# A change to a kernel

A Trainium2 kernel in raw Bass. Each change is traced through the code before it is run; then its result is given, and at the end why.

## The inputs

From the reference program:

~~~python
kernel_name = 'mk_conv_preact_d2_conv_nchw64_r2_425499'
~~~

The reference program's inputs, by name, type and shape:

~~~text
x: float32 [16, 32, 128, 128]
L0_conv_att_w1: float32 [17, 32]
L0_conv_bn_gamma: float32 [17]
L0_conv_bn_beta: float32 [17]
L0_conv_att_w2: float32 [4, 17]
L0_conv_weight: float32 [4, 32, 1, 3, 3]
L0_conv_conv1_w: float32 [32, 32]
L0_conv_conv1_b: float32 [32]
L1_conv_w_hidden: float32 [192, 32]
L1_conv_w_dw: float32 [192, 1, 3, 3]
L1_conv_norm_w: float32 [64]
L1_conv_norm_b: float32 [64]
L1_conv_w_out: float32 [32, 64]
~~~

## The kernel

This version passes the check below. Parts that the changes do not touch are left out, as marked.

~~~python
from contextlib import ExitStack
from itertools import islice
import numpy as np
import concourse.bass as bass
from concourse import mybir
EPS = 1e-5
TEMPERATURE = 30.0
X_SCALE = 256.0
TINY = 1e-30
TABLES = {"tables": (("identity", 128), ("inverse", 128), ("w_out", 64)),
          "weights": (("quarter_mean", 128), ("eye", 32), ("w1", 128), ("w2", 4), ("dyn_w", 36), ("conv1", 32),
                      ("conv1_b", 1), ("gamma", 1), ("beta", 1), ("hidden_qk", 32), ("dw_qk", 9), ("hidden_v", 32),
                      ("dw_v", 9), ("norm_w", 1), ("norm_b", 1))}
def constants():
    p = np.arange(128)
    same_channel = (p[:, None] % 32 == p[None, :] % 32).astype(np.float32)
    out = {"identity": np.eye(128, dtype=np.float32), "quarter_mean": same_channel / 4}
    out["eye"] = np.tile(np.eye(32, dtype=np.float32), (4, 1))
    u, v = np.meshgrid(np.arange(8), np.arange(8), indexing="ij")
    u, v = u.ravel(), v.ravel()
    spectra = np.zeros((9, 3, 64, 10, 10), np.float64)
    for dy in range(3):
# ... lines 23 to 29 left out
    row, tap = np.divmod(np.arange(72), 9)
# ... lines 31 to 34 left out
    out["inverse"] = np.tile(both, (2, 1)).astype(np.float32)
    return out
def build(nc, t, out):
    f32, f16 = mybir.dt.float32, mybir.dt.float16
    ALU, ACT, X_AXIS = mybir.AluOpType, mybir.ActivationFunctionType, mybir.AxisListType.X
    x = t["x"]
    NB, C, H, W = x.shape
    PIX = H * W
    Q = 4
    QPIX = PIX // Q
    NCH = QPIX // 512
    WP = W + 2
    HALF = H // 2 + 2
    BAND = H // Q + 2
    WIN = 100
    LAST = 2 * NB - 1
    def dram(name, shape, dt):
        return nc.dram_tensor(name, shape, dt, kind="Internal").ap()
# ... lines 53 to 55 left out
    with ctx:
        def sb(name, cols, dt=f32, rows=128):
            return ctx.enter_context(nc.sbuf_tensor(name, [rows, cols], dt))[:, :]
        banks = [ctx.enter_context(nc.psum_tensor(f"bank{i}", [128, 512], f32))[:, :] for i in range(8)]
        def semaphore(name):
            return ctx.enter_context(nc.semaphore(name))
        def positive(value):
            return not isinstance(value, int) or value > 0
        s_small_in = semaphore("small_in")
        s_x_in = [semaphore(f"x_in{s}") for s in range(3)]
        s_x2_out = [semaphore(f"x2_out{s}") for s in range(3)]
        s_pads_stored = semaphore("pads_stored")
        s_xn_out = semaphore("xn_out")
        s_transforms_in = semaphore("transforms_in")
        s_xs_in = [semaphore(f"xs_in{s}") for s in range(2)]
        s_res_in = semaphore("res_in")
        s_out_stored = semaphore("out_stored")
        s_x_edges = semaphore("x_edges")
        s_pads_zero = semaphore("pads_zero")
        s_pool_consts = semaphore("pool_consts")
        s_win_room = semaphore("win_room")
        s_prep = semaphore("prep")
        s_prep_qk = semaphore("prep_qk")
        s_prep_v = semaphore("prep_v")
        s_qk_t = semaphore("qk_t")
        s_v_t = semaphore("v_t")
        s_hidden_hi = semaphore("hidden_hi")
        s_v_hi = semaphore("v_hi")
        s_low_qk = semaphore("low_qk")
        s_low_parts = semaphore("low_parts")
        s_taps_mm = semaphore("taps_mm")
        s_taps = semaphore("taps")
        s_g_mm = semaphore("g_mm")
        s_g_ready = semaphore("g_ready")
        s_st = {k: semaphore(f"st{k}") for k in (1, 2)}
        s_mv = semaphore("mv")
        s_mean_mm = semaphore("mean_mm")
        s_dev = semaphore("dev")
        s_dev_sq = semaphore("dev_sq")
        s_varq = semaphore("varq")
        s_var_mm = semaphore("var_mm")
        s_ve = semaphore("ve")
        s_rstd = semaphore("rstd")
        s_neg_mean = semaphore("neg_mean")
        s_centred = semaphore("centred")
        s_halo_zero = semaphore("halo_zero")
        s_shift1 = semaphore("shift1")
        s_quarter_xn = semaphore("quarter_xn")
        s_pooled_mm = semaphore("pooled_mm")
        s_pooled = semaphore("pooled")
        s_hid_mm = semaphore("hid_mm")
        s_hid = semaphore("hid")
        s_hid_relu = semaphore("hid_relu")
        s_logit_mm = semaphore("logit_mm")
        s_neg_max = semaphore("neg_max")
        s_neg_max_t = semaphore("neg_max_t")
        s_gate_exp = semaphore("gate_exp")
        s_gate_den = semaphore("gate_den")
        s_gate = semaphore("gate")
        s_chan_scale = semaphore("chan_scale")
        s_exps = semaphore("exps")
        s_exp_inv = semaphore("exp_inv")
        s_att = semaphore("att")
        s_att_mm = semaphore("att_mm")
        s_att_all = semaphore("att_all")
        s_agg = semaphore("agg")
        s_taps_w = semaphore("taps_w")
        s_conv_w = semaphore("conv_w")
        s_conv_mm = semaphore("conv_mm")
        s_x2_ready = semaphore("x2_ready")
        s_scale2 = semaphore("scale2")
        s_shift2 = semaphore("shift2")
        s_xh_ready = semaphore("xh_ready")
        s_x2n_ready = semaphore("x2n_ready")
        s_xl_ready = semaphore("xl_ready")
        s_win_ready = semaphore("win_ready")
        s_hidden_mm = semaphore("hidden_mm")
        s_h_ready = semaphore("h_ready")
        s_q_mm = semaphore("q_mm")
        s_q_copied = semaphore("q_copied")
        s_k_mm = semaphore("k_mm")
        s_prod_ready = semaphore("prod_ready")
        s_inverse_mm = semaphore("inverse_mm")
        s_y_ready = semaphore("y_ready")
        s_pixel_stats = semaphore("pixel_stats")
        s_pixel_mean = semaphore("pixel_mean")
        s_y_centred = semaphore("y_centred")
        s_var_eps = semaphore("var_eps")
        s_root = semaphore("root")
        s_y_norm = semaphore("y_norm")
        s_turned = semaphore("turned")
        s_t_copied = semaphore("t_copied")
        s_v_mm = semaphore("v_mm")
        s_gated = semaphore("gated")
        s_project_mm = semaphore("project_mm")
        s_res_done = semaphore("res_done")
        def at(ap, offset, *dims):
            return bass.AP(tensor=ap.tensor, offset=ap.offset + offset, ap=[ap.ap[0]] + [list(d) for d in dims])
        v_banks = [banks[3], banks[5], banks[7]]
        k_banks = [banks[2], banks[3], banks[4]]
        i_banks = [banks[5], banks[7]]
        taps_banks = [banks[5], banks[6]]
        WORDS = 53200
        arena = sb("arena", WORDS)
        top = [0]
        def take(cols, dt=f32):
            words = cols if dt == f32 else (cols + 1) // 2
            a = arena[:, top[0]:top[0] + words]
            top[0] += words
            assert top[0] <= WORDS, top[0]
            return a if dt == f32 else a.bitcast(dt)
        def take_tables(name):
            pack, first = take(t[name].shape[1]), 0
            for n, cols in TABLES[name]:
                small[n] = pack[:, first:first + cols]
                first += cols
            return pack
# ... lines 173 to 190 left out
        ones_row = take(128)
        conv_w = [take(9 * 32) for _ in range(2)]
        st1, st2 = take(6 * NCH), take(6 * NCH)
        tiny |= {n: take(c) for n, c in (
            ("mv", 4), ("mean", 2), ("dev", 2), ("dev_sq", 2), ("varq", 2), ("ve", 2), ("rstds", 2), ("neg_mean", 1),
            ("x2_bias0", 1), ("x2_bias1", 1), ("shift1", 1), ("scale2", 1), ("shift2", 1),
# ... lines 197 to 201 left out
        top[0] = phases
        hwin = take(128 * 128)
        Y = take(64 * 64)
        q_sb = [take(512) for _ in range(2)]
        prod = [take(1024) for _ in range(4)]
        gated = [take(512) for _ in range(2)]
        res = take(2048)
        xs_1, xs_0 = [take(HALF * WP, f16) for _ in range(2)]
        xs = [xs_0, xs_1]
        assert stage1_end <= top[0] - (HALF * WP + 1) // 2
        G_q = take(64 * 64)
        G_k = take(64 * 128)
        win = [take(1632, f16) for _ in range(2)]
        block = ctx.enter_context(nc.Block())
        def image(b):
            return b if 0 <= b < NB else None
        def psum_of(t, r):
            return banks[r] if t == 0 else banks[(4, 5, 6, 0)[r]]
        PIECES = ((0, 0), (0, 1), (0, 2), (0, 3), (1, 3), (1, 0), (1, 1), (1, 2))
        def columns(k):
            t, r = PIECES[k]
            return slice(1024 * r + 512 * t, 1024 * r + 512 * t + 512)
        @block.sync
        def _(sp):
            def load_x(b, quarters):
                flat = x[b].rearrange("c h w -> c (h w)")
                for q in quarters:
                    first, last = max(q * (H // Q) - 1, 0), min((q + 1) * (H // Q) + 1, H)
                    at_row = first - (q * (H // Q) - 1)
                    sp.dma_start(xq[b % 3][32 * q:32 * q + 32, at_row * W:(at_row + last - first) * W],
                                 flat[:, first * W:last * W]).then_inc(s_x_in[b % 3], 16)
            def store_x2(b):
                rows = x2_d[b].rearrange("ch (r c e) -> ch r c e", r=4, c=4)
                for c in range(4):
                    sp.dma_start(rows[:, :, c, :], x2[b % 3][32 * c:32 * c + 32, :].rearrange("p (r e) -> p r e", r=4)).then_inc(
                        s_x2_out[b % 3], 16)
            def store_xn(b):
                for part, buf in ((0, xh), (1, xl)):
                    rows = xn_d[b, part, :, 1:H + 1, :].rearrange("ch (r c y) w -> ch r c (y w)", r=4, c=4)
                    for c in range(4):
                        sp.dma_start(rows[:, :, c, :], buf[32 * c:32 * c + 32, :].rearrange("p (r e) -> p r e", r=4)).then_inc(
                            s_xn_out, 16)
            def load_transforms():
                for buf, name in ((spectra, "spectra"), (row_mask, "row_mask"), (tap_rows, "tap_rows")):
                    rows, cols = t[name].shape
                    sp.dma_start(buf[0:rows, 0:cols], t[name]).then_inc(s_transforms_in, 16)
            def load_xs(b, half):
                for g in range(4):
                    src = xn_d[b, g % 2, :, half * (H // 2):half * (H // 2) + HALF, :].rearrange("c h w -> c (h w)")
                    sp.dma_start(xs[half][32 * g:32 * g + 32, :], src).then_inc(s_xs_in[half], 16)
# ... lines 252 to 260 left out
            for b in range(-1, NB + 2):
# ... lines 262 to 274 left out
                if b == NB - 3:
                    sp.wait_ge(s_xn_out, 128 * (older + 1))
                    sp.wait_ge(s_pads_stored, 32)
                    load_xs(0, 0)
            def image_rows(base, b, half, jr, s):
                first = (half * 8 + 2 * s + jr) * 8 * W
                return base[b, :, half * (PIX // 2):(half + 1) * (PIX // 2)].rearrange(
                    "c (l r) -> c l r", l=2)[:, :, first - half * (PIX // 2):first - half * (PIX // 2) + 8 * W]
            def load_res(b, half):
                for jr in range(2):
                    for s in range(2):
                        p0 = 64 * jr + 32 * s
                        sp.dma_start(res[p0:p0 + 32, :].rearrange("p (l r) -> p l r", l=2),
                                     image_rows(x2_d, b, half, jr, s)).then_inc(s_res_in, 16)
            def store_res(b, half):
                for jr in range(2):
                    for s in range(2):
                        p0 = 64 * jr + 32 * s
                        sp.dma_start(image_rows(out.rearrange("b c h w -> b c (h w)"), b, half, jr, s),
                                     res[p0:p0 + 32, :].rearrange("p (l r) -> p l r", l=2)).then_inc(s_out_stored, 16)
            sp.wait_ge(s_xn_out, 128 * NB)
            load_xs(0, 1)
            load_res(0, 0)
            def unit_dma(u, prev, here, nxt):
                sp.wait_ge(s_v_mm, 8 * u)
                if nxt is not None:
                    load_xs(*nxt)
                sp.wait_ge(s_res_done, 4 * u)
                store_res(*prev)
                sp.wait_ge(s_out_stored, 64 * u)
                if here is not None:
                    load_res(*here)
# ... lines 307 to 313 left out
        def _(pool):
            pool.memset(powers, -0.5).then_inc(s_pool_consts, 1)
            pool.memset(ones_row, 1.0).then_inc(s_pool_consts, 1)
            for s in range(3):
                pool.memset(xq[s][0:32, 0:W], 0.0).then_inc(s_x_edges, 1)
                pool.wait_ge(s_x_edges, 2 * s + 1)
                pool.memset(xq[s][96:128, (BAND - 1) * W:BAND * W], 0.0).then_inc(s_x_edges, 1)
                pool.wait_ge(s_x_edges, 2 * s + 2)
            pool.wait_ge(s_prep_v, 1)
            pool.memset(xh.bitcast(f32), 0.0).then_inc(s_pads_zero, 1)
            pool.memset(xl.bitcast(f32), 0.0).then_inc(s_pads_zero, 1)
            for s in range(2):
                pool.memset(win[s][:, 16 * WIN:1632].bitcast(f32), 0.0).then_inc(s_win_room, 1)
            pool.wait_ge(s_pool_consts, 2)
            pool.wait_ge(s_pads_zero, 2)
            pool.wait_ge(s_win_room, 2)
            for b in range(-1, NB + 1):
                pool.wait_ge(s_ve, b + 2)
                pool.tensor_tensor(tiny["rstds"], tiny["ve"], powers[:, 0:2], ALU.pow).then_inc(s_rstd, 1)
                pool.wait_ge(s_rstd, b + 2)
                if b + 1 < NB:
                    pool.wait_ge(s_centred, 4 * (b + 1) + 1)
                    pool.memset(xq[(b + 1) % 3][0:32, 0:W], 0.0).then_inc(s_halo_zero, 1)
                    pool.wait_ge(s_halo_zero, 2 * (b + 1) + 1)
                    pool.wait_ge(s_centred, 4 * (b + 1) + 4)
                    pool.memset(xq[(b + 1) % 3][96:128, (BAND - 1) * W:BAND * W], 0.0).then_inc(s_halo_zero, 1)
                    pool.wait_ge(s_halo_zero, 2 * (b + 2))
            def roots(u):
                for p in range(8):
                    pool.wait_ge(s_var_eps, 8 * u + p + 1)
                    slot = slice(8 * (p % 4), 8 * (p % 4) + 8)
                    pool.tensor_tensor(tiny["rstd"][:, slot], tiny["var_eps"][:, slot], powers, ALU.pow).then_inc(s_root, 1)
                    pool.wait_ge(s_root, 8 * u + p + 1)
            for u in range(2 * NB):
                roots(u)
        @block.tensor
        def _(pe):
# ... lines 351 to 388 left out
            TAPS = ((0, 1), (0, 0), (0, 2), (1, 0), (1, 2), (2, 0), (2, 2), (1, 1), (2, 1))
# ... lines 390 to 411 left out
            def transform_step(step):
                for m in range(24 * step // 18, 24 * (step + 1) // 18):
                    if m % 16 == 0:
                        pe.wait_ge(s_taps, m // 16 + 1)
                    if m > 3:
                        pe.wait_ge(s_g_ready, m - 3)
                    pe.matmul(banks[m % 4], spectra[0:96, 128 * m:128 * m + 128], taps[m // 16][0:96, :],
                              start=True, stop=True).then_inc(s_g_mm, 1)
# ... lines 420 to 431 left out
            def hidden_group(u, g, ring):
                if g % 4 == 0:
                    pe.wait_ge(s_win_ready, 8 * u + g // 4 + 1)
                if g < 2 and positive(8 * u):
                    pe.wait_ge(s_q_copied, 8 * u)
                if ring == 4 and g == 1:
                    pe.wait_ge(s_x2_ready, NCH * NB)
                if positive(32 * u + g + 1 - ring):
                    pe.wait_ge(s_h_ready, 32 * u + g + 1 - ring)
                w = win[g // 4 % 2]
                for i in range(4):
                    first = (4 * (g % 4) + i) * WIN
                    for low, high in ((0, 64), (64, WIN)):
                        mm = pe.matmul(banks[g % ring][low:high, 128 * i:128 * i + 128], w[:, first + low:first + high], hidden_w,
                                       start=True, stop=True)
                mm.then_inc(s_hidden_mm, 1)
            def v_chunk(u, half, k, jr, groups, between, before_last=None):
                chunk = 2 * k + jr
                if chunk == 0:
                    pe.wait_ge(s_prod_ready, 16 * u + 14)
                if chunk in (1, 2):
                    pe.wait_ge(s_y_ready, 8 * (u + 1) - 2 + chunk)
                if chunk > 2:
                    pe.wait_ge(s_gated, 8 * u + chunk - 2)
                for tap in range(9):
                    if tap == 8 and before_last is not None:
                        before_last()
                    dy, dx = tap // 3, tap % 3
                    for s in range(2):
                        row = 8 * (2 * s + jr) + dy
                        mm = pe.matmul(v_banks[chunk % 3][64 * s:64 * s + 64, :], v_w[:, 64 * tap:64 * tap + 64],
                                       at(xs[half], row * WP + 32 * k + dx, [32 * WP, 2], [WP, 8], [1, 32]),
                                       start=tap == 0, stop=tap == 8)
                    if (tap + 1) * groups // 9 > tap * groups // 9:
                        between()
                mm.then_inc(s_v_mm, 1)
            def turn(u, k, jr):
                pe.wait_ge(s_y_norm, 8 * u + 2 * k + jr + 1)
                if k + jr > 0:
                    pe.wait_ge(s_t_copied, 8 * u + 2 * k + jr)
                for i in range(4):
                    tr = pe.transpose(t_bank[:, 128 * i:128 * i + 128],
                                      at(Y, 8 * k + 4 * jr + i, [32, 128]), ident)
                tr.then_inc(s_turned, 1)
            def project(u, k):
                if k > 0:
                    pe.wait_ge(s_res_done, 4 * u + k)
                for jr in range(2):
                    pe.wait_ge(s_gated, 8 * u + 2 * k + jr + 1)
                    mm = pe.matmul(f_bank[64 * jr:64 * jr + 64, :], small["w_out"], gated[jr], start=True, stop=True)
                mm.then_inc(s_project_mm, 1)
            def front(u, half, tail):
                groups = iter(range(32 if u is not None else 0))
                def hidden(n=1):
                    for g in islice(groups, n):
                        hidden_group(u, g, 4 if tail is None else 3)
                if tail is None:
                    hidden(8)
                    beside(NB, 5)
                    hidden(8)
                    beside(NB, 7)
                    hidden(16)
                    return
                v_half = 1 - half
                hidden(2)
                for k in range(4):
                    v_chunk(tail, v_half, k, 1, (4, 5, 4, 3)[k], hidden)
                    if k > 0:
                        project(tail, k - 1)
                    turn(tail, k, 0)
                    if k < 3:
                        v_chunk(tail, v_half, k + 1, 0, (5, 5, 4)[k], hidden)
                    if k < 3 or u is None:
                        turn(tail, k, 1)
            def spectral(u, half, tail):
                def q_octet(m):
                    if positive(8 * u + m - 1):
                        pe.wait_ge(s_q_copied, 8 * u + m - 1)
                    for pair in range(4):
                        for par in range(2):
                            ch = 8 * m + 2 * pair + par
                            mm = pe.matmul(banks[m % 2][64 * par:64 * par + 64, 128 * pair:128 * pair + 128],
                                           G_q[0:WIN, 64 * ch:64 * ch + 64], hwin[0:WIN, 128 * ch:128 * ch + 128], start=True, stop=True)
                    mm.then_inc(s_q_mm, 1)
                def k_quad(n, octet=None):
                    if positive(16 * u + n - 2):
                        pe.wait_ge(s_prod_ready, 16 * u + n - 2)
                    if n == 1 and tail is not None:
                        pe.wait_ge(s_gated, 8 * u - 1)
                    if n == 2 and tail is not None:
                        pe.wait_ge(s_t_copied, 8 * u)
                    for pair in range(2):
                        for part in range(2):
                            if octet is not None and pair == 1 and part == 1:
                                inverse_inputs(octet)
                            for par in range(2):
                                ch = 4 * n + 2 * pair + par
                                mm = pe.matmul(k_banks[n % 3][64 * par:64 * par + 64, 256 * part + 128 * pair:256 * part + 128 * pair + 128],
                                               G_k[0:WIN, 128 * ch + 64 * part:128 * ch + 64 * part + 64],
                                               hwin[0:WIN, 128 * (64 + ch):128 * (64 + ch) + 128], start=True, stop=True)
                    mm.then_inc(s_k_mm, 1)
                def inverse_inputs(m):
                    pe.wait_ge(s_prod_ready, 16 * u + 2 * m + 2)
                    if positive(8 * u + m - 1):
                        pe.wait_ge(s_y_ready, 8 * u + m - 1)
                    if m == 1 and tail is not None:
                        pe.wait_ge(s_gated, 8 * u)
                def inverse_octet(m):
                    for part in range(2):
                        for par in range(2):
                            for lam in range(2):
                                mm = pe.matmul(i_banks[par][64 * lam:64 * lam + 64, 256 * (m % 2):256 * (m % 2) + 256],
                                               small["inverse"][64 * par:64 * par + 64, 64 * part:64 * part + 64],
                                               at(prod[m % 4][64 * par:64 * par + 64, :], 256 * part + 64 * lam, [512, 2], [128, 2], [1, 64]),
                                               start=part == 0, stop=part == 1)
                    mm.then_inc(s_inverse_mm, 1)
                pe.wait_ge(s_h_ready, 32 * (u + 1))
                q_octet(0)
                if tail is not None:
                    turn(tail, 3, 1)
                for m in range(8):
                    if m < 7:
                        q_octet(m + 1)
                    if m in (2, 4, 6):
                        k_quad(2 * m, m - 1)
                        inverse_octet(m - 2)
                        inverse_octet(m - 1)
                    else:
                        k_quad(2 * m)
                    k_quad(2 * m + 1)
                    if m == 0 and tail is not None:
                        project(tail, 3)
                v_chunk(u, half, 0, 0, 0, None, lambda: inverse_inputs(7))
                inverse_octet(6)
                inverse_octet(7)
            front(0, 0, None)
            spectral(0, 0, None)
            for b in range(NB - 1):
                for half in (1, 0):
# ... lines 571 to 578 left out
        def _(act):
# ... lines 580 to 586 left out
            def evacuate(b, k):
                if k == 0 and b > 2:
                    act.wait_ge(s_xl_ready, 4 * (b - 2))
                t, r = PIECES[k]
                act.wait_ge(s_conv_mm, NCH * b + (r + 1 if t == 0 else 8))
                act.activation(x2[b % 3][:, columns(k)], psum_of(t, r), ACT.Identity, bias=tiny[f"x2_bias{b % 2}"]).then_inc(s_x2_ready, 1)
            def centre_x(b, i):
                if b is not None:
                    act.wait_ge(s_neg_mean, b + 1)
                    piece = xq[b % 3][:, (0, 9, 17, 25)[i] * W:(9, 17, 25, 34)[i] * W]
                    act.activation(piece, piece, ACT.Identity, bias=tiny["neg_mean"]).then_inc(s_centred, 1)
            def norm(b, i):
                if b is not None:
                    act.wait_ge(s_shift2, b + 1)
                    act.wait_ge(s_x2_out[b % 3], 64 * (b // 3 + 1))
                    piece = x2[b % 3][:, QPIX // 2 * i:QPIX // 2 * (i + 1)]
                    act.activation(piece, piece, ACT.Identity, bias=tiny["shift2"], scale=tiny["scale2"]).then_inc(s_x2n_ready, 1)
            def high(b, i):
                if b is not None:
                    rows = slice(16 * i, 16 * i + 16)
                    act.wait_ge(s_x2n_ready, 2 * b + 1 + i)
                    if b == 0:
                        act.wait_ge(s_pads_stored, 32)
                    if b > 0:
                        act.wait_ge(s_xn_out, 128 * b)
                    act.activation(xh.rearrange("p (h w) -> p h w", w=WP)[:, rows, 1:W + 1],
                                   x2[b % 3].rearrange("p (h w) -> p h w", w=W)[:, rows, :], ACT.Copy).then_inc(s_xh_ready, 1)
            def gate_exp(b):
                if b is not None:
                    act.wait_ge(s_pooled, b + 1)
                    act.activation(tiny["gate_exp"], tiny["pooled"], ACT.Exp, scale=-1.0).then_inc(s_gate_exp, 1)
            def attention_exps(b):
                if b is not None:
                    act.wait_ge(s_neg_max_t, b + 1)
                    act.activation(tiny["exps"][0:1, :], stats_psum[0:1, 8:12], ACT.Exp, scale=1.0 / TEMPERATURE,
                                   bias=tiny["neg_max_t"][0:1, :], accum_out=tiny["exp_sum"][0:1, :]).then_inc(s_exps, 1)
            k_rows = G_k.rearrange("p (c m) -> p c m", m=128)
            q_rows = G_q.rearrange("p (c m) -> p c m", m=64)
            def transforms(first, last):
                for i in range(first, last):
                    act.wait_ge(s_g_mm, i + 1)
                    dst = k_rows[:, :, 8 * i:8 * i + 8] if i < 16 else q_rows[:, :, 8 * i - 128:8 * i - 120]
                    act.activation(dst, banks[i % 4].rearrange("p (m c) -> p c m", m=8), ACT.Copy).then_inc(s_g_ready, 1)
# ... lines 630 to 657 left out
            def windows_out(u, g, ring):
                pr, k = g // 4, g % 4
                first = 64 * (pr // 4) + 32 * (pr // 2 % 2) + 8 * k + 4 * (pr % 2)
                act.wait_ge(s_hidden_mm, 32 * u + g + 1)
                act.activation(h_rows[0:WIN, :, first:first + 4],
                               banks[g % ring][0:WIN, :].rearrange("p (i c) -> p c i", i=4), ACT.Copy).then_inc(s_h_ready, 1)
            def turned_out(u, k, jr):
                act.wait_ge(s_turned, 8 * u + 2 * k + jr + 1)
                if k > 0:
                    act.wait_ge(s_project_mm, 4 * u + k)
                for lam in range(2):
                    ins = act.activation(at(gated[jr], 256 * lam, [32, 8], [8, 4], [1, 8]),
                                         at(banks[4], 64 * lam, [8, 8], [128, 4], [1, 8]), ACT.Identity,
                                         bias=tiny["v_shift"], scale=tiny["v_scale"])
                ins.then_inc(s_t_copied, 1)
            def front(u, tail):
                groups = iter(range(32 if u is not None else 0))
                def some(n):
                    for g in islice(groups, n):
                        windows_out(u, g, 4 if tail is None else 3)
                if tail is None:
                    some(8)
                    high(NB - 2, 0)
                    high(NB - 2, 1)
                    some(8)
                    norm(NB - 1, 0)
                    norm(NB - 1, 1)
                    some(16)
                    high(NB - 1, 0)
                    high(NB - 1, 1)
                    act.wait_ge(s_xl_ready, 4 * NB)
                    return
                for p, groups_before in enumerate((6, 5, 5, 5, 4, 4, 3)):
                    some(groups_before)
                    turned_out(tail, p // 2, p % 2)
                if u is None:
                    turned_out(tail, 3, 1)
            def spectral(u, tail):
                if tail is not None:
                    turned_out(tail, 3, 1)
                for m in range(8):
                    act.wait_ge(s_q_mm, 8 * u + m + 1)
                    if positive(16 * u + 2 * m - 2):
                        act.wait_ge(s_prod_ready, 16 * u + 2 * m - 2)
                    act.activation(q_sb[m % 2], banks[m % 2], ACT.Copy).then_inc(s_q_copied, 1)
                    if m % 2 == 1 and m >= 3:
                        inverse_out(u, m // 2 - 1)
                inverse_out(u, 3)
            def inverse_out(u, e):
                act.wait_ge(s_inverse_mm, 8 * u + 2 * e + 2)
                for par in range(2):
                    act.activation(Y_out[:, 16 * e + par:16 * e + 16:2, :, :],
                                   i_banks[par].rearrange("p (c s j) -> p c s j", s=2, j=32), ACT.Copy).then_inc(s_y_ready, 1)
            front(0, None)
            spectral(0, None)
# ... lines 713 to 722 left out
        def _(dve):
            T = tiny
# ... lines 725 to 767 left out
            def low_v():
                dve.wait_ge(s_v_hi, 1)
                dve.tensor_tensor(v_w[64:128, 0:512], banks[7][64:128, :], v_w[64:128, 0:512], ALU.subtract)
                dve.tensor_tensor(v_w[64:128, 512:576], banks[0][64:128, 0:64], v_w[64:128, 512:576], ALU.subtract).then_inc(s_low_parts, 1)
            def mask_taps(i):
                dve.wait_ge(s_taps_mm, i + 1)
                dve.tensor_tensor(taps[i][0:96, :], taps_banks[i][0:96, :], row_mask[0:96, :], ALU.mult).then_inc(s_taps, 1)
            stats_bank = banks[7]
            def first_stats(b, pieces):
                if b is not None:
                    dve.wait_ge(s_x_in[b % 3], 64 * (b // 3 + 1))
                    for k in pieces:
                        dve.bn_stats(st1[:, 6 * k:6 * k + 6], xq[b % 3][:, W + 512 * k:W + 512 * k + 512]).then_inc(s_st[1], 1)
            def second_stats(b, pieces):
                if b is not None:
                    for k in pieces:
                        dve.wait_ge(s_x2_ready, NCH * b + k + 1)
                        dve.bn_stats(st2[:, 6 * k:6 * k + 6], x2[b % 3][:, columns(k)]).then_inc(s_st[2], 1)
            def low(b, i):
                if b is not None:
                    dve.wait_ge(s_xh_ready, 2 * b + 1 + i // 2)
                    rows = slice(8 * i, 8 * i + 8)
                    padded = lambda a: a.rearrange("p (h w) -> p h w", w=WP)[:, rows, 1:W + 1]
                    dve.tensor_tensor(padded(xl), x2[b % 3].rearrange("p (h w) -> p h w", w=W)[:, rows, :], padded(xh),
                                      ALU.subtract).then_inc(s_xl_ready, 1)
            def aggregate(turn, prev, after):
                if prev is not None:
                    dve.wait_ge(s_st[2], NCH * (prev + 1))
                    last = dve.bn_aggr(T["mv"][:, 0:2], st2)
                if after is not None:
                    dve.wait_ge(s_st[1], NCH * (after + 1))
                    last = dve.bn_aggr(T["mv"][:, 2:4], st1)
                last.then_inc(s_mv, 1)
                dve.wait_ge(s_mv, turn)
            def quarter_variance(turn, after):
                dve.wait_ge(s_mean_mm, turn)
                if after is not None:
                    dve.tensor_scalar(T["neg_mean"], stats_bank[:, 1:2], -1.0, None, ALU.mult).then_inc(s_neg_mean, 1)
                    dve.tensor_tensor(T[f"x2_bias{after % 2}"], small["conv1_b"], stats_bank[:, 1:2], ALU.add)
                dve.tensor_copy(T["mean"], stats_bank[:, 0:2])
                dve.tensor_tensor(T["dev"], T["mv"][:, 0:4:2], stats_bank[:, 0:2], ALU.subtract).then_inc(s_dev, 1)
                dve.wait_ge(s_dev, turn)
                dve.tensor_tensor(T["dev_sq"], T["dev"], T["dev"], ALU.mult).then_inc(s_dev_sq, 1)
                dve.wait_ge(s_dev_sq, turn)
                dve.tensor_tensor(T["varq"], T["dev_sq"], T["mv"][:, 1:4:2], ALU.add).then_inc(s_varq, 1)
            def variance_eps(turn):
                dve.wait_ge(s_var_mm, turn)
                dve.tensor_scalar(T["ve"], stats_bank[:, 2:4], EPS, None, ALU.add).then_inc(s_ve, 1)
            def shifts(turn, prev, after):
                dve.wait_ge(s_rstd, turn)
                if prev is not None:
                    dve.tensor_scalar(T["scale2"], T["rstds"][:, 0:1], X_SCALE, None, ALU.mult).then_inc(s_scale2, 1)
                    dve.wait_ge(s_scale2, prev + 1)
                    dve.scalar_tensor_tensor(T["shift2"], T["mean"][:, 0:1], -1.0, T["scale2"], ALU.mult, ALU.mult).then_inc(s_shift2, 1)
                if after is not None:
                    dve.scalar_tensor_tensor(T["shift1"], T["mean"][:, 1:2], -1.0, T["rstds"][:, 1:2], ALU.mult, ALU.mult).then_inc(s_shift1, 1)
                    dve.wait_ge(s_shift1, after + 1)
                    dve.scalar_tensor_tensor(T["quarter_xn"], T["mv"][:, 2:3], T["rstds"][:, 1:2], T["shift1"], ALU.mult,
                                             ALU.add).then_inc(s_quarter_xn, 1)
            def pooled(b):
                if b is not None:
                    dve.wait_ge(s_pooled_mm, b + 1)
                    dve.tensor_copy(T["pooled"], stats_bank[:, 4:5]).then_inc(s_pooled, 1)
            def hidden_layer(b):
                if b is not None:
                    dve.wait_ge(s_hid_mm, b + 1)
                    dve.tensor_scalar(T["hid"], stats_bank[:, 5:6], T["gammas"], small["beta"], ALU.mult, ALU.add).then_inc(s_hid, 1)
                    dve.wait_ge(s_hid, b + 1)
                    dve.tensor_scalar(T["hid_relu"], T["hid"], 0.0, None, ALU.max).then_inc(s_hid_relu, 1)
            def channel_scale(b):
                if b is not None:
                    dve.wait_ge(s_gate_exp, b + 1)
                    dve.tensor_scalar(T["gate_den"], T["gate_exp"], 1.0, None, ALU.add).then_inc(s_gate_den, 1)
                    dve.wait_ge(s_gate_den, b + 1)
                    dve.reciprocal(T["gate"], T["gate_den"]).then_inc(s_gate, 1)
                    dve.wait_ge(s_gate, b + 1)
                    dve.tensor_scalar(T["chan_scale"], T["gate"], T["rstds"][:, 1:2], None, ALU.mult).then_inc(s_chan_scale, 1)
            def logit_max(b):
                if b is not None:
                    dve.wait_ge(s_logit_mm, b + 1)
                    dve.tensor_reduce(T["neg_max"][0:1, :], stats_bank[0:1, 8:12], X_AXIS, ALU.max, negate=True).then_inc(s_neg_max, 1)
                    dve.wait_ge(s_neg_max, b + 1)
                    dve.tensor_scalar(T["neg_max_t"][0:1, :], T["neg_max"][0:1, :], 1.0 / TEMPERATURE, None, ALU.mult).then_inc(s_neg_max_t, 1)
            def attention(b):
                if b is not None:
                    dve.wait_ge(s_exps, b + 1)
                    dve.reciprocal(T["exp_inv"][0:1, :], T["exp_sum"][0:1, :]).then_inc(s_exp_inv, 1)
                    dve.wait_ge(s_exp_inv, b + 1)
                    dve.tensor_scalar(T["att"][0:1, :], T["exps"][0:1, :], T["exp_inv"][0:1, :], None, ALU.mult).then_inc(s_att, 1)
# ... lines 857 to 905 left out
            Y4 = Y.rearrange("p (s c j) -> p s c j", s=2, j=32)
            over = lambda a: a.rearrange("p (s j) -> p s j", s=2).unsqueeze(2).broadcast_to([128, 2, 64, 4])
            def window(u, half, r, b=None):
                if positive(32 * u + 4 * (r - 1)):
                    dve.wait_ge(s_hidden_mm, 32 * u + 4 * (r - 1))
                if r == 0:
                    dve.wait_ge(s_xs_in[half], 64 * (b + 1))
                dve.tensor_copy(win[r % 2][:, 0:16 * WIN].rearrange("p (j y x) -> p j y x", y=10, x=10),
                                     at(xs[half], 8 * r * WP, [8, 16], [WP, 10], [1, 10])).then_inc(s_win_ready, 1)
            def pixel_stats(u, p):
                if p == 0:
                    dve.wait_ge(s_y_ready, 8 * (u + 1))
                for s in range(2):
                    for j in range(0, 4, 2):
                        first = 24 * (p % 4) + 12 * s + 3 * j
                        ins = dve.bn_stats(T["pixel_stats"][:, first:first + 6], at(Y, 2048 * s + 4 * p + j, [32, 64], [1, 2]))
                ins.then_inc(s_pixel_stats, 1)
            def variance(u, p):
                dve.wait_ge(s_pixel_stats, 8 * u + p + 1)
                slot = slice(8 * (p % 4), 8 * (p % 4) + 8)
                dve.tensor_scalar(T["var_eps"][:, slot], at(T["pixel_stats"], 24 * (p % 4) + 2, [3, 8]), 1.0 / 64, EPS, ALU.mult,
                                  ALU.add).then_inc(s_var_eps, 1)
                dve.tensor_copy(T["pixel_mean"][:, slot], at(T["pixel_stats"], 24 * (p % 4) + 1, [3, 8])).then_inc(s_pixel_mean, 1)
            def centre(u, p):
                piece = Y4[:, :, :, 4 * p:4 * p + 4]
                dve.wait_ge(s_pixel_mean, 8 * u + p + 1)
                dve.tensor_tensor(piece, piece, over(T["pixel_mean"][:, 8 * (p % 4):8 * (p % 4) + 8]), ALU.subtract).then_inc(s_y_centred, 1)
            def scale(u, p):
                piece = Y4[:, :, :, 4 * p:4 * p + 4]
                dve.wait_ge(s_root, 8 * u + p + 1)
                dve.wait_ge(s_y_centred, 8 * u + p + 1)
                slot = slice(8 * (p % 4), 8 * (p % 4) + 8)
                dve.tensor_tensor(piece, piece, over(T["rstd"][:, slot]), ALU.mult).then_inc(s_y_norm, 1)
            def gate(u, k, jr):
                dve.wait_ge(s_t_copied, 8 * u + 2 * k + jr + 1)
                dve.wait_ge(s_v_mm, 8 * u + 2 * k + jr + 1)
                dve.tensor_tensor(gated[jr], gated[jr], v_banks[(2 * k + jr) % 3], ALU.mult).then_inc(s_gated, 1)
            def residual(u, k):
                dve.wait_ge(s_project_mm, 4 * u + k + 1)
                if k == 0:
                    dve.wait_ge(s_res_in, 64 * (u + 1))
                piece = at(res, 32 * k, [1024, 2], [W, 8], [1, 32])
                dve.tensor_tensor(piece, banks[6].rearrange("p (l r w) -> p l r w", l=2, r=8), piece, ALU.add).then_inc(s_res_done, 1)
            def front(u, half, tail):
                rows = iter(range(2, 8) if u is not None else ())
                def windows(n=1):
                    for r in islice(rows, n):
                        window(u, half, r)
                if tail is None:
                    second_stats(NB - 1, range(4, NCH))
                    aggregate(NB + 2, NB - 1, None)
                    windows(2)
                    quarter_variance(NB + 2, None)
                    low(NB - 2, 0)
                    low(NB - 2, 1)
                    variance_eps(NB + 2)
                    shifts(NB + 2, NB - 1, None)
                    low(NB - 2, 2)
                    low(NB - 2, 3)
                    windows(4)
                    for i in range(4):
                        low(NB - 1, i)
                    return
                for p in range(3):
                    pixel_stats(tail, p)
                    variance(tail, p)
                    if p == 1:
                        centre(tail, 0)
                scale(tail, 0)
                windows()
                centre(tail, 1)
                scale(tail, 1)
                windows()
                for p in range(8):
                    if p < 5:
                        pixel_stats(tail, p + 3)
                        variance(tail, p + 3)
                    if p < 7 or u is None:
                        gate(tail, p // 2, p % 2)
                    if p < 6:
                        centre(tail, p + 2)
                        scale(tail, p + 2)
                    if p in (2, 4, 6):
                        residual(tail, p // 2 - 1)
                    if p > 0:
                        windows()
            def spectral(u, tail, nxt):
                if tail is not None:
                    gate(tail, 3, 1)
                for n in range(16):
                    m, second = n // 2, n % 2
                    dve.wait_ge(s_q_copied, 8 * u + m + 1)
                    dve.wait_ge(s_k_mm, 16 * u + n + 1)
                    if positive(8 * u + m - 3):
                        dve.wait_ge(s_inverse_mm, 8 * u + m - 3)
                    parts = lambda a: a.rearrange("p (part x) -> p part x", part=2)
                    dve.tensor_tensor(parts(prod[m % 4][:, 512 * second:512 * second + 512]), parts(k_banks[n % 3]),
                                      q_sb[m % 2][:, 256 * second:256 * second + 256].unsqueeze(1).broadcast_to([128, 2, 256]),
                                      ALU.mult).then_inc(s_prod_ready, 1)
                    if n == 1 and tail is not None:
                        residual(tail, 3)
                    if nxt is not None and n in (8, 11):
                        window(nxt[0], nxt[1], (n - 8) // 3, nxt[2])
            dve.wait_ge(s_win_room, 2)
            window(0, 0, 0, 0)
            window(0, 0, 1, 0)
            front(0, 0, None)
            dve.wait_ge(s_xn_out, 128 * NB)
            spectral(0, None, (1, 1, 0))
# ... lines 1015 to 1023 left out
def kernel(**inputs):
    import concourse.bacc as bacc
    from concourse.bass_utils import run_bass_kernel_spmd
    a = {n: np.asarray(v) for n, v in inputs.items()}
    def padded(v, rows):
        return np.pad(v, ((0, rows - v.shape[0]), (0, 0)))
    def column(v):
        return v.reshape(-1, 1)
# ... lines 1032 to 1035 left out
    arrays = {
# ... lines 1037 to 1039 left out
        "dyn_w": np.tile(dyn.transpose(1, 0, 2, 3).reshape(32, 36), (4, 1)),
        "conv1": np.tile(a["L0_conv_conv1_w"].T, (4, 1)),
        "conv1_b": np.tile(column(a["L0_conv_conv1_b"]), (4, 1)),
# ... lines 1043 to 1045 left out
        "hidden_v": np.tile(hidden[128:], (2, 1)), "dw_v": np.tile(dw[128:], (2, 1)),
        "norm_w": np.tile(column(a["L1_conv_norm_w"]), (2, 1)), "norm_b": np.tile(column(a["L1_conv_norm_b"]), (2, 1)),
# ... lines 1048 to 1054 left out
    t = {n: nc.dram_tensor(f"{n}_in", v.shape, mybir.dt.from_np(v.dtype), kind="ExternalInput").ap() for n, v in arrays.items()}
    out = nc.dram_tensor("out", a["x"].shape, mybir.dt.float32, kind="ExternalOutput").ap()
# ... lines 1057 to 1060 left out
~~~

## The check

Each version is built for the chip and then run in the instruction-level simulator with its race detector on. The run must end, and the outputs must be finite and agree with the reference within bounds. A version can fail by a data race, a semaphore race, a deadlock, NaN or inf, wrong values, a read of memory that it has not written, or a refusal by the build. The simulator fills memory that was never written with NaN and refuses most reads of bytes that still belong to an earlier tile. The race detector takes semaphore waits and drains, with what follows from them, as order. Queue order serves between TensorE's matmuls and transposes, except in the row-tile case below; on another engine it does not order a compute instruction's write after an earlier compute instruction's read, whatever the distance. It also counts as data races, when nothing orders them, two engines on one PSUM bank and 32-partition quadrant, reads included; two matmuls from different row tiles of one tiling mode into one bank and quadrant; and two Pool instructions in which different Q7 cores both read or both write the same 16 partitions, the cores being counted from each operand's start partition. A wait on an engine's compute instruction covers its earlier compute instructions. Most reads of SBUF or PSUM bytes last written under another tensor's name are refused, padding included.

## Change 1, to the kernel above

~~~diff
--- before.py
+++ after.py
@@ -203,7 +203,7 @@
         hwin = take(128 * 128)
         Y = take(64 * 64)
         q_sb = [take(512) for _ in range(2)]
-        prod = [take(1024) for _ in range(4)]
+        prod = [take(1024) for _ in range(3)]
         gated = [take(512) for _ in range(2)]
         res = take(2048)
         xs_1, xs_0 = [take(HALF * WP, f16) for _ in range(2)]
@@ -211,7 +211,7 @@
         assert stage1_end <= top[0] - (HALF * WP + 1) // 2
         G_q = take(64 * 64)
         G_k = take(64 * 128)
-        win = [take(1632, f16) for _ in range(2)]
+        win = [take(1632, f16) for _ in range(4)]
         block = ctx.enter_context(nc.Block())
         def image(b):
             return b if 0 <= b < NB else None
@@ -322,11 +322,11 @@
             pool.wait_ge(s_prep_v, 1)
             pool.memset(xh.bitcast(f32), 0.0).then_inc(s_pads_zero, 1)
             pool.memset(xl.bitcast(f32), 0.0).then_inc(s_pads_zero, 1)
-            for s in range(2):
+            for s in range(4):
                 pool.memset(win[s][:, 16 * WIN:1632].bitcast(f32), 0.0).then_inc(s_win_room, 1)
             pool.wait_ge(s_pool_consts, 2)
             pool.wait_ge(s_pads_zero, 2)
-            pool.wait_ge(s_win_room, 2)
+            pool.wait_ge(s_win_room, 4)
             for b in range(-1, NB + 1):
                 pool.wait_ge(s_ve, b + 2)
                 pool.tensor_tensor(tiny["rstds"], tiny["ve"], powers[:, 0:2], ALU.pow).then_inc(s_rstd, 1)
@@ -438,14 +438,14 @@
                     pe.wait_ge(s_x2_ready, NCH * NB)
                 if positive(32 * u + g + 1 - ring):
                     pe.wait_ge(s_h_ready, 32 * u + g + 1 - ring)
-                w = win[g // 4 % 2]
+                w = win[g // 4 % 4]
                 for i in range(4):
                     first = (4 * (g % 4) + i) * WIN
                     for low, high in ((0, 64), (64, WIN)):
                         mm = pe.matmul(banks[g % ring][low:high, 128 * i:128 * i + 128], w[:, first + low:first + high], hidden_w,
                                        start=True, stop=True)
                 mm.then_inc(s_hidden_mm, 1)
-            def v_chunk(u, half, k, jr, groups, between, before_last=None):
+            def v_chunk(u, half, k, jr, groups, between):
                 chunk = 2 * k + jr
                 if chunk == 0:
                     pe.wait_ge(s_prod_ready, 16 * u + 14)
@@ -454,8 +454,6 @@
                 if chunk > 2:
                     pe.wait_ge(s_gated, 8 * u + chunk - 2)
                 for tap in range(9):
-                    if tap == 8 and before_last is not None:
-                        before_last()
                     dy, dx = tap // 3, tap % 3
                     for s in range(2):
                         row = 8 * (2 * s + jr) + dy
@@ -542,7 +540,7 @@
                             for lam in range(2):
                                 mm = pe.matmul(i_banks[par][64 * lam:64 * lam + 64, 256 * (m % 2):256 * (m % 2) + 256],
                                                small["inverse"][64 * par:64 * par + 64, 64 * part:64 * part + 64],
-                                               at(prod[m % 4][64 * par:64 * par + 64, :], 256 * part + 64 * lam, [512, 2], [128, 2], [1, 64]),
+                                               at(prod[m % 3][64 * par:64 * par + 64, :], 256 * part + 64 * lam, [512, 2], [128, 2], [1, 64]),
                                                start=part == 0, stop=part == 1)
                     mm.then_inc(s_inverse_mm, 1)
                 pe.wait_ge(s_h_ready, 32 * (u + 1))
@@ -561,9 +559,12 @@
                     k_quad(2 * m + 1)
                     if m == 0 and tail is not None:
                         project(tail, 3)
-                v_chunk(u, half, 0, 0, 0, None, lambda: inverse_inputs(7))
+                pe.wait_ge(s_prod_ready, 16 * u + 14)
+                pe.wait_ge(s_y_ready, 8 * u + 6)
                 inverse_octet(6)
+                pe.wait_ge(s_prod_ready, 16 * u + 16)
                 inverse_octet(7)
+                v_chunk(u, half, 0, 0, 0, None)
             front(0, 0, None)
             spectral(0, 0, None)
             for b in range(NB - 1):
@@ -906,11 +907,11 @@
             Y4 = Y.rearrange("p (s c j) -> p s c j", s=2, j=32)
             over = lambda a: a.rearrange("p (s j) -> p s j", s=2).unsqueeze(2).broadcast_to([128, 2, 64, 4])
             def window(u, half, r, b=None):
-                if positive(32 * u + 4 * (r - 1)):
-                    dve.wait_ge(s_hidden_mm, 32 * u + 4 * (r - 1))
+                if positive(32 * u + 4 * (r - 3)):
+                    dve.wait_ge(s_hidden_mm, 32 * u + 4 * (r - 3))
                 if r == 0:
                     dve.wait_ge(s_xs_in[half], 64 * (b + 1))
-                dve.tensor_copy(win[r % 2][:, 0:16 * WIN].rearrange("p (j y x) -> p j y x", y=10, x=10),
+                dve.tensor_copy(win[r % 4][:, 0:16 * WIN].rearrange("p (j y x) -> p j y x", y=10, x=10),
                                      at(xs[half], 8 * r * WP, [8, 16], [WP, 10], [1, 10])).then_inc(s_win_ready, 1)
             def pixel_stats(u, p):
                 if p == 0:
@@ -947,14 +948,13 @@
                 piece = at(res, 32 * k, [1024, 2], [W, 8], [1, 32])
                 dve.tensor_tensor(piece, banks[6].rearrange("p (l r w) -> p l r w", l=2, r=8), piece, ALU.add).then_inc(s_res_done, 1)
             def front(u, half, tail):
-                rows = iter(range(2, 8) if u is not None else ())
+                rows = iter(range(4, 8) if u is not None else ())
                 def windows(n=1):
                     for r in islice(rows, n):
                         window(u, half, r)
                 if tail is None:
                     second_stats(NB - 1, range(4, NCH))
                     aggregate(NB + 2, NB - 1, None)
-                    windows(2)
                     quarter_variance(NB + 2, None)
                     low(NB - 2, 0)
                     low(NB - 2, 1)
@@ -972,7 +972,6 @@
                     if p == 1:
                         centre(tail, 0)
                 scale(tail, 0)
-                windows()
                 centre(tail, 1)
                 scale(tail, 1)
                 windows()
@@ -980,6 +979,8 @@
                     if p < 5:
                         pixel_stats(tail, p + 3)
                         variance(tail, p + 3)
+                    if p > 0:
+                        windows()
                     if p < 7 or u is None:
                         gate(tail, p // 2, p % 2)
                     if p < 6:
@@ -987,8 +988,6 @@
                         scale(tail, p + 2)
                     if p in (2, 4, 6):
                         residual(tail, p // 2 - 1)
-                    if p > 0:
-                        windows()
             def spectral(u, tail, nxt):
                 if tail is not None:
                     gate(tail, 3, 1)
@@ -996,19 +995,19 @@
                     m, second = n // 2, n % 2
                     dve.wait_ge(s_q_copied, 8 * u + m + 1)
                     dve.wait_ge(s_k_mm, 16 * u + n + 1)
-                    if positive(8 * u + m - 3):
-                        dve.wait_ge(s_inverse_mm, 8 * u + m - 3)
+                    if positive(8 * u + m - 2):
+                        dve.wait_ge(s_inverse_mm, 8 * u + m - 2)
                     parts = lambda a: a.rearrange("p (part x) -> p part x", part=2)
-                    dve.tensor_tensor(parts(prod[m % 4][:, 512 * second:512 * second + 512]), parts(k_banks[n % 3]),
+                    dve.tensor_tensor(parts(prod[m % 3][:, 512 * second:512 * second + 512]), parts(k_banks[n % 3]),
                                       q_sb[m % 2][:, 256 * second:256 * second + 256].unsqueeze(1).broadcast_to([128, 2, 256]),
                                       ALU.mult).then_inc(s_prod_ready, 1)
                     if n == 1 and tail is not None:
                         residual(tail, 3)
-                    if nxt is not None and n in (8, 11):
-                        window(nxt[0], nxt[1], (n - 8) // 3, nxt[2])
-            dve.wait_ge(s_win_room, 2)
-            window(0, 0, 0, 0)
-            window(0, 0, 1, 0)
+                    if nxt is not None and n in (8, 10, 11, 13):
+                        window(nxt[0], nxt[1], (8, 10, 11, 13).index(n), nxt[2])
+            dve.wait_ge(s_win_room, 4)
+            for r in range(4):
+                window(0, 0, r, 0)
             front(0, 0, None)
             dve.wait_ge(s_xn_out, 128 * NB)
             spectral(0, None, (1, 1, 0))
~~~

### Trace

1. The diff, in order.
- `prod` goes from four slots of 1024 words to three; everything taken after it shifts down.
- `win` goes from two slots of 1632 f16 to four.
- Pool clears the tails of four `win` slots; its wait on `s_win_room` becomes 4.
- `hidden_group` reads `win[g // 4 % 4]`.
- `v_chunk` loses `before_last`.
- `inverse_octet` reads `prod[m % 3]`.
- The end of PE's `spectral` puts octets 6 and 7 before `v_chunk`, with explicit waits on `s_prod_ready` and `s_y_ready`.
- `window` uses `r % 4` and waits for `32 * u + 4 * (r - 3)`.
- DVE's `front` takes rows 4 to 7, drops some `windows` calls and moves the loop's call before `gate`.
- DVE's `spectral` waits for `8 * u + m - 2`, writes `prod[m % 3]`, and fills four windows at n = 8, 10, 11, 13.
- Four windows are filled before the first `front`.

2. Space. `prod` gives back 1024 words and `win` takes 2 x 816 = 1632, a net of +608 words (2432 bytes). With H = W = 128 the printed takes after `phases` are 16384 + 4096 + 1024 + 3072 + 1024 + 2048 + 2 x 4290 + 4096 + 8192 + 3264 = 51780 words. `WORDS` is 53200, so `phases` must be at most 1420, against 2028 before. The takes that form `phases` are in the left-out lines 173 to 190, so the total cannot be closed.

3. `assert stage1_end <= top[0] - (HALF * WP + 1) // 2` loses 1024 words of room. `stage1_end` also rests on left-out takes. A refusal remains possible but is not shown by any printed line.

4. Aliasing after the shift. `gated`, `res` and `xs_1` now lie 1024 words lower, over stage-1 buffers. `load_xs(0, 1)` and `load_res(0, 0)` follow `sp.wait_ge(s_xn_out, 128 * NB)`, and DVE's first `prod` write follows the same wait. By then every store of `xh` and `xl` has landed, and the reads of `x2` that made them are over. `xs_0`, loaded earlier, is the one that the assertion guards. `win` still lies above `G_k`.

5. `win` tails. Pool writes columns 1600 to 1631 of four slots, and DVE waits for `s_win_room` 4 before any window. The windows write columns 0 to 1599. PE's last slice ends at 15 x 100 + 100 = 1600. All bytes have a writer, under the same arena tensor.

6. Does `window` overwrite a slot that is still being read? Slot r % 4 was last read by groups 4(r-4) to 4(r-4)+3, which end at count 32u + 4(r-3). For r = 4 that is 32u + 4; for r = 7, 32u + 16. For r = 0 of the next unit it is 32u - 12, where window 4 of the previous unit ended (32(u-1) + 20). The counts match exactly. PE's `s_win_ready` count 8u + g//4 + 1 still names window g//4, since the windows keep their order.

7. Does filling four windows in `spectral` read `xs` too early? Window 0 of the next unit waits for `s_xs_in[half]`, and rows 1 to 3 follow it on DVE. The half was last used by the unit two earlier, whose `v_chunk` calls end in the `front` before this `spectral`; SP can therefore load it without anything later from DVE. For r = 3 the wait is 32 x next unit, and those groups all ran in the finished `front`. No cycle.

8. `front` with no tail. PE groups 0 to 15 use windows 0 to 3, already filled. DVE runs `aggregate`, `quarter_variance`, two `low` calls, `variance_eps` and `shifts`, then windows 4 to 7. `variance_eps` needs `s_var_mm`. `beside` is partly left out, but its calls stand after groups 7 and 15, none of which needs a window not yet written. Groups 16 on need window 4, which waits only for hidden count 4. ACT's `high(NB - 2, ...)` lies after its first eight groups, so `low` is fed. This closes.

9. `front` with a tail: can the earlier `windows()` block a `gate` that PE needs?
- Window 4, after `scale(tail, 1)`, needs groups 0 to 3. PE has two before chunk 1 and four inside it; chunk 1 waits only for `s_y_ready`.
- Window 5 (p = 1) needs groups up to 7, in chunk 2, after `turn(tail, 0, 0)`, which needs y_norm 1, already done.
- Window 6 (p = 2) needs group 11, in chunk 3, which needs `s_gated` 1 from p = 0, and `turn(tail, 0, 1)`, which needs y_norm 2.
- Window 7 (p = 3) needs group 15, still in chunk 3.
Chunk 4 holds groups 16 to 20 (windows 4 and 5), chunk 5 groups 21 to 24 (5 and 6), chunk 6 groups 25 to 28 (6 and 7). The hidden groups total 2+4+5+5+5+4+4+3 = 32. ACT's `some` counts run in step. No deadlock here.

10. `prod` with three slots, within a unit. For m = 3 the previous owner is octet 0, count 8u + 1, and the wait is 8u + 3 - 2. For m = 7, octet 4, count 8u + 5. Correct. Progress: PE runs octets 0 and 1 after `k_quad(4, 1)`, 2 and 3 after `k_quad(8, 3)`, 4 and 5 after `k_quad(12, 5)`. `inverse_inputs(5)` needs product count 12, whose n = 10, 11 need octet 2, already run. n = 14, 15 need octet 4, run at PE's m = 6. The chain moves.

11. Across units, eight is not a multiple of three. At the next unit m = 0 takes slot 0, last read by octet 6 (count 8u + 7), but `s_inverse_mm` is awaited only to 8u + 6. m = 1 takes slot 1, last read by octet 7 (8u + 8), and waits for 8u + 7. Is this a race? DVE also runs `dve.wait_ge(s_k_mm, 16 * u + n + 1)`, and the first `k_quad` of the next unit follows both octets on PE. The Trainium skill's TensorE page states that MATMULs start and complete in program order, and a wait on a matmul covers the engine's earlier matmuls. This line closes it.

12. The end of `spectral`. Octet 6 needs products n = 12, 13: the wait for 16u + 14 covers them. It overwrites banks 5 and 7 after octets 4 and 5; `s_y_ready` 8u + 6 covers `inverse_out(u, 2)`. ACT reaches that evacuation after q copy 7, which needs product 12 and `q_octet(7)`, already issued. Octet 7 waits for 16u + 16, and its column half was evacuated with octet 5. ACT waits for both octets before reading, so PE and ACT are not in those banks together.

13. `v_chunk` chunk 0 writes bank 3. The last `k_quad` there is n = 13 (13 % 3 = 1), read by product 14. Next unit's group 2 in bank 2 follows product 16 from the wait before octet 7. Groups 0 and 1 wait for `s_q_copied`. Chunks 1 and 2 still wait for `s_y_ready` 8u + 7 and 8u + 8.

14. Weighing. The ordering and values close throughout. The riskiest new access is DVE's write of `prod[0]` and `prod[1]` at the start of a unit; the `s_k_mm` wait closes it. What remains is the unformed arena total and the tighter `stage1_end` assertion, a possible refusal only. The forecast is a pass.

Verdict before the run: it passes the check (chance of passing: 80 in 100).

### Result

The version passed the check. It also gave the right result on a Trainium2 chip.

## Why change 1 passed

A near version failed with a data race:

~~~text
RaceCondition: Single-core race (core 0)
READ(arena) without proper synchronization with prior op WRITE(arena) which is DVE instruction #883, but this READ is only synchronized with DVE instructions through #882.
Prior Instruction I-39140 : DVE TensorTensor wait:S[inverse_mm]>=4 out=[dt.float32@arena_set+23018:[[53200, 128], [1, 512]]] in=[dt.float32@bank3_set:[[512, 128], [1, 512]], dt.float32@arena_set+21738:[[53200, 128], [0, 2], [1, 256]]] op=AluOpType.mult  update:S[prod_ready]++1
[cut]
~~~

From that version to this one:

~~~diff
--- before.py
+++ after.py
@@ -560,6 +560,8 @@
                     if m == 0 and tail is not None:
                         project(tail, 3)
+                pe.wait_ge(s_prod_ready, 16 * u + 14)
+                pe.wait_ge(s_y_ready, 8 * u + 6)
                 inverse_octet(6)
-                inverse_inputs(7)
+                pe.wait_ge(s_prod_ready, 16 * u + 16)
                 inverse_octet(7)
                 v_chunk(u, half, 0, 0, 0, None)
~~~

The easiest place to break is PE's tail of `spectral`, where octets 6 and 7 now precede `v_chunk`. In the kernel before the change, octet 6 followed `v_chunk`, whose chunk 0 begins with `pe.wait_ge(s_prod_ready, 16 * u + 14)` and which reached `inverse_inputs(7)` at its last tap. Moving the octets ahead removes that cover. The new line `pe.wait_ge(s_prod_ready, 16 * u + 14)` restores it.

The near version lacks that line. Its message shows a DVE write of prod with `wait:S[inverse_mm]>=4`, so u = 0 and m = 6, and `bank3` makes it n = 13: product 14, the second half of `prod[0]`. The message does not print the reader; it is likely `inverse_octet(6)`. Before it PE had waited only to product 13, in `k_quad(15)`, which fits "only synchronized with DVE instructions through #882".

The companion line `pe.wait_ge(s_y_ready, 8 * u + 6)` keeps octet 6 from overwriting columns of banks 5 and 7 before ACT's `inverse_out(u, 2)`. Without it PE had waited only to 8u + 4; that second hazard is not run on its own. The deciding rule is the check's, borne out by the message: a cross-engine read needs a semaphore wait that covers its write.

The trace in hindsight. The forecast was right. Step 12 decided it: the wait for 16u + 14 covers products n = 12 and 13, and `s_y_ready` at 8u + 6 covers the evacuation of octets 4 and 5. No step that the forecast rests on is found false. Steps 2 and 3 left the arena total and the `stage1_end` assertion open because the takes are left out; the build settles both. The near version's write at 23018 puts `prod[0]` at 22506 and so `phases` at 1002, below the 1420 allowed: 51780 + 1002 = 52782 of 53200 words. Step 8 calls `beside` partly left out, but none of its body is printed; its list also omits `low(NB - 2, 2)` and `low(NB - 2, 3)`, which stand before windows 4 to 7 and are fed by the same `high` calls. Its progress is settled by the pass only in the simulator and on the one chip result.

To carry over. When work is moved ahead of a call whose opening waits had covered it, list those waits and check that each operand's producer count and each bank's evacuation count is awaited again before the first moved instruction that needs it.
